# A change to a kernel

A Trainium2 kernel in raw Bass. Each change is traced through the code before it is run; then its result is given, and at the end why.

## The inputs

From the reference program:

~~~python
kernel_name = 'mk_adaln_attn_ffn_d1_seqx_r8_0e911f'
~~~

The reference program's inputs, by name, type and shape:

~~~text
x: float32 [32, 32, 128]
itok_B_0_15: int32 [32]
itok_B_0_2: int32 [32]
L0_cond_weights: float32 [16, 128, 128]
L0_cond_b: float32 [16, 128]
L0_attn_time_decay: float32 [128]
L0_attn_time_first: float32 [128]
L0_attn_time_mix_key: float32 [1, 1, 128]
L0_attn_time_mix_value: float32 [1, 1, 128]
L0_attn_time_mix_receptance: float32 [1, 1, 128]
L0_attn_w_key: float32 [128, 128]
L0_attn_w_value: float32 [128, 128]
L0_attn_w_receptance: float32 [128, 128]
L0_attn_w_output: float32 [128, 128]
L0_attn_rms_key: float32 [128]
L0_attn_rms_value: float32 [128]
L0_attn_rms_receptance: float32 [128]
L0_attn_rms_output: float32 [128]
L0_cond2_W1: float32 [128, 32]
L0_cond2_b1: float32 [32]
L0_cond2_v: float32 [32]
L0_ffn_shared_gate: float32 [128, 352]
L0_ffn_shared_up: float32 [128, 352]
L0_ffn_shared_down: float32 [352, 128]
L0_ffn_routed_gate: float32 [7, 128, 352]
L0_ffn_routed_up: float32 [7, 128, 352]
L0_ffn_routed_down: float32 [7, 352, 128]
L0_ffn_Wr: float32 [128, 7]
L0_ffn_routing_bias: float32 [7]
~~~

## The kernel

This version passes the check below. Parts that the changes do not touch are left out, as marked.

~~~python
from contextlib import ExitStack
import concourse.bass as bass
from concourse import mybir
ALU = mybir.AluOpType
ACT = mybir.ActivationFunctionType
AX_X = mybir.AxisListType.X
F32 = mybir.dt.float32
F32R = mybir.dt.float32r
BF16 = mybir.dt.bfloat16
I32 = mybir.dt.int32
P = 128
B, T, D = 32, 32, 128
SUBJECTS = 16
GATHER = {"vector": (0, 7), "scalar": (7, 14), "gpsimd": (14, 16)}
TILES = B * T // P
HALVES = 2
HB = B // HALVES
HT = TILES // HALVES
N = HB * T
TP = T + 1
HID = 352
CH = [(0, 128), (128, 128), (256, HID - 256)]
NCH = len(CH)
E_ROUTED = 7
E_ALL = E_ROUTED + 1
A_DIM = 32
GU = 2 * HID
PACK = GU + NCH * D
ROUND = 12582912.0
RMS_EPS = 1e-8
TINY = 1e-5
WIDE = 128
BIG = 1e30
COL = {n: i for i, n in enumerate(
    ["decay", "first", "mix_k", "mix_v", "mix_r", "rms_k", "rms_v", "rms_r", "rms_o"])}
def adaln_attention_ffn(nc, x, x_t, subject, prompt_type, cond, cols, attn_w, w1, b1_v,
                        router_w, router_b, experts, out):
    ctx = ExitStack()
    with ctx:
        def sb(name, shape, dt=F32):
            return ctx.enter_context(nc.sbuf_tensor(name, shape, dt))
        def sem(name):
            return ctx.enter_context(nc.semaphore(name))
# ... lines 44 to 48 left out
        vec = sb("vec", [P, len(COL)])
        aw = sb("aw", [P, 4, D])
# ... lines 51 to 57 left out
        ident = sb("ident", [P, P])
        ones = sb("ones", [P, P])
# ... lines 60 to 77 left out
        abs_sum = sb("abs_sum", [P, 4])
        w_mean = sb("w_mean", [P, 4])
        w_scale = sb("w_scale", [P, 4])
        w_back = sb("w_back", [P, 4])
        w_round = sb("w_round", [P, 4, D])
        w_clip = sb("w_clip", [P, 4, D])
        w_q = sb("w_q", [P, 4, D], BF16)
        h_pad = sb("h_pad", [P, HALVES, HB, TP])
        shifted = sb("shifted", [P, HALVES, 3, N])
        mixed = sb("mixed", [P, HALVES, 3, N])
        square = sb("square", [P, HALVES, 3, N])
        weighted = sb("weighted", [P, HALVES, 3, N])
# ... lines 90 to 107 left out
        x2 = sb("x2", [P, TILES, D])
# ... lines 109 to 130 left out
        acc_sb = square[:, :, 0, :]
        final = weighted[:].rearrange("p h m n -> p (h m n)")[:, 0:TILES * D].rearrange(
            "p (n d) -> p n d", n=TILES)
        ps = [ctx.enter_context(nc.psum_tensor(f"ps{i}", [P, 512], F32)) for i in range(8)]
        gate_ps, up_ps, bc_ps, acc_ps = ps[0:2], ps[2:4], ps[4:6], ps[6:8]
        def tiles(ap):
            return ap.rearrange("p (n c) -> p n c", n=HT)
        def steps(ap):
            return ap.rearrange("p (b t) -> p b t", t=T)
        def lane(ap, n):
            return ap.broadcast_to([P, n])
        names = """in_subj in_vec in_aw in_small in_x in_type in_cond stored
            const_ready zeros_ready zero_ready ident_ready one_less_done decay_done log_w_ready scan_ready abs_ready
            tot_ready w_mean_ready w_q_ready back_ready penalty_ready count_ready ptype_ready
            h_ps h_ready shift_ready mix_ready square_ready weighted_ready weighted_r weighted_t sumsq_ready
            meansq_ready rms_ready scale_ready scale_bc quant_ready proj_ready back_bc back_sb
            k_ready eps_ready val_ready newv_ready e2v_ready r_ready exp_r_ready dec_arg_ready new_arg_ready dec_ready new_ready
            old_arg_ready new_u_arg_ready e1_ready e2_ready lead_ready alpha_ready old_v_ready numerator_ready o_ready sq_o wo_ready wo_t sumsq_o meansq_o rms_o scale_o
            bc_o quant_o out_ps x2_ready x2_t_ps x2_t_ready w1_ps tanh_ready score_ps
            soft_arg exp_s blocks_ready pooled_ps y_ready y_hi_ready y_split logit_ps
            exp_l route_ready vec_step pool_step pool_in
            weight_split column_ready expert_used bc_ready yw_ready yw_hi_ready yw_split gu_ready silu_ready
            hid_ready hid_hi_ready hid_split acc_ready acc_out out_t out_ready""".split()
        s = {n: sem(n) for n in names}
        gathered = {k: sem("gathered_" + k) for k in GATHER}
        table = "a subject's number is a row of the table of subjects"
        def gather(name, engine, eng, copy):
            first, end = GATHER[name]
            eng.wait_ge(s["in_subj"], 16)
# ... lines 160 to 173 left out
        def _(sp):
            sp.dma_start(subj[:], subject).then_inc(s["in_subj"], 16)
            sp.dma_start(cond_all[:].rearrange("p s d -> p (s d)"), cond).then_inc(s["in_cond"], 16)
            x_half = x_ch[:].rearrange("p (h b) t -> p h (b t)", h=HALVES)
            sp.dma_start(x_half[:, 0, :], x_t[:, 0:N]).then_inc(in_xt[0], 16)
            sp.dma_start(aw[:].rearrange("p m d -> p (m d)"), attn_w).then_inc(s["in_aw"], 16)
            sp.dma_start(x_half[:, 1, :], x_t[:, N:]).then_inc(in_xt[1], 16)
            for g in range(4):
                sp.dma_start(ptype_i[32 * g:32 * g + 32, :],
                             prompt_type[g:g + 1, :].broadcast_to([32, TILES])
                             ).then_inc(s["in_type"], 16)
            sp.dma_start(x_tok[:], x.rearrange("b t d -> (b t) d").rearrange("(n p) d -> p n d", p=P)
                         ).then_inc(s["in_x"], 16)
            sp.dma_start(w1_sb[:], w1).then_inc(s["in_small"], 16)
            sp.dma_start(b1v[:], b1_v).then_inc(s["in_small"], 16)
            sp.dma_start(wr[:, 0:E_ROUTED], router_w).then_inc(s["in_small"], 16)
            sp.dma_start(rbias[:], router_b.broadcast_to([P, E_ROUTED])).then_inc(s["in_small"], 16)
            for k, (first, end) in GATHER.items():
                sp.wait_ge(gathered[k], HALVES * (end - first))
            for e in range(2):
                sp.dma_start(raw[:, e, :], experts[e]).then_inc(expert_in[e], 16)
            with sp.Fori(0, E_ALL // 2 - 1) as i:
                for b in range(2):
                    sp.wait_ge(s["weight_split"], i * 2 + (b + 1))
                    sp.dma_start(raw[:, b, :], experts[bass.ds(i * 2 + (b + 2), 1)].rearrange(
                        "e p n -> p (e n)")).then_inc(expert_in[b], 16)
            sp.wait_ge(s["out_ready"], 1)
            o_v = out.rearrange("b t d -> (b t) d").rearrange("(n p) d -> p n d", p=P)
            sp.dma_start(o_v[:, 0:HT, :], final[:, 0:HT, :]).then_inc(s["stored"], 16)
            sp.wait_ge(s["out_ready"], 2)
            sp.dma_start(o_v[:, HT:, :], final[:, HT:, :]).then_inc(s["stored"], 16)
            sp.wait_ge(s["stored"], 32)
        @block.gpsimd
        def _(pool):
            step = [0]
            def then(ins):
                step[0] += 1
                ins.then_inc(s["pool_step"], 1)
                pool.wait_ge(s["pool_step"], step[0])
            pool.memset(zeros[:], 0.0).then_inc(s["zeros_ready"], 1)
            pool.memset(ident[:], 0.0).then_inc(s["zero_ready"], 1)
            pool.wait_ge(s["zero_ready"], 1)
            pool.affine_select(out=ident[:], in_=ident[:], compare_op=ALU.not_equal, fill=1.0, base=0,
                               pattern=[[-1, P]], channel_multiplier=1).then_inc(s["ident_ready"], 1)
            pool.memset(ones[:], 1.0).then_inc(s["const_ready"], 1)
            pool.memset(zero_col[:], 0.0).then_inc(s["const_ready"], 1)
            pool.memset(wr[:, E_ROUTED:], 0.0).then_inc(s["const_ready"], 1)
            pool.memset(neg_half[:], -0.5).then_inc(s["const_ready"], 1)
            pool.memset(h_pad[:, :, :, 0:1], 0.0).then_inc(s["const_ready"], 1)
            pool.memset(k_pad[:, :, :, 0:1], 0.0).then_inc(s["const_ready"], 1)
            pool.memset(dec_pad[:, :, :, 0:1], 0.0).then_inc(s["const_ready"], 1)
            pool.memset(new_pad[:, :, :, 0:1], 0.0).then_inc(s["const_ready"], 1)
            pool.memset(newv_pad[:, :, :, 0:1], 0.0).then_inc(s["const_ready"], 1)
            pool.memset(blocks[:], 0.0).then_inc(s["const_ready"], 1)
            pool.wait_ge(s["const_ready"], 10)
            for g in range(4):
                then(pool.iota(diff[32 * g:32 * g + 32, :], pattern=[[1, T]], base=0,
# ... lines 231 to 245 left out
            def term(dst, kind, rows):
                then(pool.tensor_tensor(dst[:], is_kind[:, kind, :].unsqueeze(2).broadcast_to(shape),
                                        rows[:].unsqueeze(1).broadcast_to(shape), ALU.mult))
            term(mask, 0, below)
            term(mask_b, 1, above)
            then(pool.tensor_tensor(mask[:], mask[:], mask_b[:], ALU.add))
            term(mask_b, 2, other)
            then(pool.tensor_tensor(mask[:], mask[:], mask_b[:], ALU.add))
            pool.tensor_scalar(penalty[:], mask[:], BIG, -BIG, ALU.mult, ALU.add
                               ).then_inc(s["penalty_ready"], 1)
            for half in range(HALVES):
                pool.wait_ge(s["mix_ready"], 3 * half + 3)
                pool.tensor_tensor(weighted[:, half, 2, :], mixed[:, half, 2, :],
                                   vec[:, 7:8].broadcast_to([P, N]), ALU.mult
                                   ).then_inc(s["weighted_r"], 1)
            for half in range(HALVES):
                pool.wait_ge(s["meansq_ready"], half + 1)
                pool.tensor_tensor(stat[:, half, 1, :], stat[:, half, 0, :], neg_half[:], ALU.pow
                                   ).then_inc(s["rms_ready"], 1)
            def minus(dst, a, b, done):
                pool.tensor_tensor(dst, a, b, ALU.subtract).then_inc(s[done], 1)
            def wkv_args(half):
                old, new = eps[:, half, :, 0:T], eps[:, half, :, 1:TP]
                pool.wait_ge(s["eps_ready"], half + 1)
                minus(steps(dec_arg[:, half, :]), old, new, "dec_arg_ready")
                minus(steps(new_arg[:, half, :]), k_pad[:, half, :, 1:TP], new, "new_arg_ready")
                pool.wait_ge(s["new_u_arg_ready"], half + 1)
                minus(arg[:, half, 0, :], arg[:, half, 1, :], lead[:, half, :], "old_arg_ready")
            def values(half):
                pool.wait_ge(s["new_ready"], half + 1)
                pool.wait_ge(s["val_ready"], half + 1)
                pool.tensor_tensor(newv_pad[:, half, :, 1:TP], new_pad[:, half, :, 1:TP],
                                   steps(val[:, half, :]), ALU.mult).then_inc(s["newv_ready"], 1)
                pool.wait_ge(s["e2_ready"], half + 1)
                pool.tensor_tensor(prod[:, half, 2, :], e12[:, half, 1, :], val[:, half, :], ALU.mult
                                   ).then_inc(s["e2v_ready"], 1)
# ... lines 282 to 300 left out
            def split(e, pair, b):
                w = raw[:, b, :]
                pool.wait_ge(expert_in[b], (pair + 1) * 16)
                pool.tensor_tensor(w_hi[b][:], w, zero_col[:].broadcast_to([P, PACK]), ALU.add).then_inc(s["pool_in"], 1)
                pool.wait_ge(s["pool_in"], e + 1)
                pool.tensor_tensor(w_lo[b][:], w, w_hi[b][:].bitcast(F32), ALU.subtract
                                   ).then_inc(s["weight_split"], 1)
# ... lines 308 to 314 left out
        def _(act):
# ... lines 316 to 320 left out
            def per_half(f):
                for half in range(HALVES):
                    f(half)
            def shift(half):
                act.wait_ge(s["h_ready"], half + 1)
                act.wait_ge(s["one_less_done"], 1)
                for m in range(3):
                    act.activation(steps(shifted[:, half, m, :]), h_pad[:, half, :, 0:T], ACT.Identity,
                                   scale=one_less[:, m:m + 1]).then_inc(s["shift_ready"], 1)
            def squares(half):
                for m in range(3):
                    act.wait_ge(s["mix_ready"], 3 * half + m + 1)
                    act.activation(square[:, half, m, :], mixed[:, half, m, :], ACT.Square
                                   ).then_inc(s["square_ready"], 1)
# ... lines 335 to 337 left out
            def backs(half):
                for m in range(3):
                    act.wait_ge(s["back_bc"], 3 * half + m + 1)
                    act.activation(back[:, half, m, :], ps[4 * half][:], ACT.Copy
                                   ).then_inc(s["back_sb"], 1)
# ... lines 343 to 360 left out
            def weigh_o(half):
                act.wait_ge(s["o_ready"], half + 1)
                act.activation(square[:, half, 0, :], mixed_o[:, half, :], ACT.Square
                               ).then_inc(s["sq_o"], 1)
                act.activation(weighted[:, half, 0, :], mixed_o[:, half, :], ACT.Identity,
                               scale=vec[:, 8:9]).then_inc(s["wo_ready"], 1)
            per_half(weigh_o)
            def x2_copy(half):
                act.wait_ge(s["x2_t_ps"], half + 1)
                act.activation(x2_t[:, half, :], ps[4 * half + 1][:], ACT.Copy
                               ).then_inc(s["x2_t_ready"], 1)
            def score_tanh(half):
                act.wait_ge(s["w1_ps"], half + 1)
                act.wait_ge(s["in_small"], 64)
                act.activation(tanh_t[:, half, :], ps[4 * half + 2][0:A_DIM, :], ACT.Tanh,
                               bias=b1v[:, 0:1]).then_inc(s["tanh_ready"], 1)
            def softmax(half):
                act.wait_ge(s["soft_arg"], half + 1)
                act.activation(soft[:, half], scores[:, half], ACT.Exp).then_inc(s["exp_s"], 1)
# ... lines 380 to 385 left out
            def y_copy(half):
                act.wait_ge(s["pooled_ps"], half + 1)
                act.activation(y[:, half, :], ps[4 * half + 1][:], ACT.Copy).then_inc(s["y_ready"], 1)
                act.activation(y_hi[:, half, :], ps[4 * half + 1][:], ACT.Copy
                               ).then_inc(s["y_hi_ready"], 1)
# ... lines 391 to 394 left out
            def yw_high(n, b):
                act.wait_ge(s["yw_ready"], n + 1)
                act.activation(yw_hi[b][:], yw, ACT.Copy).then_inc(s["yw_hi_ready"], 1)
            def chunk(q, b, c):
                rows = CH[c][1]
                act.wait_ge(s["gu_ready"], q + 1)
                act.activation(silu[0:rows, b, :], gate_ps[b][0:rows, :], ACT.Silu
                               ).then_inc(s["silu_ready"], 1)
            def high(q, b, c):
                rows = CH[c][1]
                act.wait_ge(s["hid_ready"], q + 1)
                act.activation(hid_hi[c][0:rows, :], hid[0:rows, b, :], ACT.Copy
                               ).then_inc(s["hid_hi_ready"], 1)
            for c in range(NCH):
                chunk(c, c % 2, c)
                if c:
                    high(c - 1, (c - 1) % 2, c - 1)
            def body(i, last):
                for u in range(4):
                    for c in range(NCH):
                        k = NCH * u + c
                        if not (last and u == 3):
                            chunk(i * (4 * NCH) + (k + 3), (k + 3) % 2, c)
                        if last and u == 3 and c == 0:
                            act.wait_ge(s["acc_ready"], 1)
                        if not (last and u == 3 and c > 0):
                            high(i * (4 * NCH) + (k + 2), k % 2, (c + 2) % NCH)
                        if c == 0 and not (last and u >= 2):
                            yw_high(i * 4 + (u + 2), u % 2)
            with act.Fori(0, E_ALL // 2 - 1) as i:
                body(i, False)
            body(E_ALL // 2 - 1, True)
            for half in range(HALVES):
                act.wait_ge(*((s["acc_ready"], 1) if half == 0 else (s["expert_used"], E_ALL)))
                act.activation(acc_sb[:, half, :], acc_ps[half][:], ACT.Copy).then_inc(s["acc_out"], 1)
        @block.vector
        def _(v):
            step = [0]
            def then(ins):
                step[0] += 1
                ins.then_inc(s["vec_step"], 1)
                v.wait_ge(s["vec_step"], step[0])
            def weight_sums():
                v.wait_ge(s["in_aw"], 16)
                v.tensor_reduce(abs_sum[:], aw[:], AX_X, ALU.add, apply_absolute_value=True
                                ).then_inc(s["abs_ready"], 1)
            def note(ins):
                step[0] += 1
                ins.then_inc(s["vec_step"], 1)
                return step[0]
            gather("vector", mybir.EngineType.DVE, v, v.tensor_copy)
# ... lines 446 to 449 left out
            v.wait_ge(s["decay_done"], 1)
            v.tensor_scalar(log_w[:], decay[:], -1.0, None, ALU.mult).then_inc(s["log_w_ready"], 1)
            v.wait_ge(s["log_w_ready"], 1)
            v.wait_ge(s["const_ready"], 10)
            then(v.tensor_scalar(scan_w[:, :, 1:TP], h_pad[:, 0, :, 0:1].broadcast_to([P, HB, T]),
                                 log_w[:, 0:1], None, ALU.add))
            v.memset(scan_w[:, :, 0:1], -BIG).then_inc(s["scan_ready"], 1)
            def per_half(f):
                for half in range(HALVES):
                    f(half)
            def h_out(half):
                v.wait_ge(s["h_ps"], half + 1)
                v.tensor_tensor(h_pad[:, half, :, 1:TP], steps(ps[4 * half][:]),
                                cond_w[:, half * HB:(half + 1) * HB, D:D + 1].broadcast_to([P, HB, T]),
                                ALU.add).then_inc(s["h_ready"], 1)
            def mix(half):
                v.wait_ge(s["h_ready"], half + 1)
                for m in range(3):
                    v.wait_ge(s["shift_ready"], 3 * half + m + 1)
                    v.scalar_tensor_tensor(out=steps(mixed[:, half, m, :]), in0=h_pad[:, half, :, 1:TP],
                                           scalar=vec[:, 2 + m:3 + m], in1=steps(shifted[:, half, m, :]),
                                           op0=ALU.mult, op1=ALU.add).then_inc(s["mix_ready"], 1)
            def weigh(half):
                for m in range(2):
                    v.wait_ge(s["mix_ready"], 3 * half + m + 1)
                    v.tensor_scalar(weighted[:, half, m, :], mixed[:, half, m, :], vec[:, 5 + m:6 + m],
                                    None, ALU.mult).then_inc(s["weighted_ready"], 1)
            h_out(0)
            mix(0)
            v.wait_ge(s["tot_ready"], 1)
            v.tensor_scalar(w_mean[:], ps[7][:, 0:4], 1.0 / (D * D), TINY, ALU.mult, ALU.max
                            ).then_inc(s["w_mean_ready"], 1)
            h_out(1)
            weigh(0)
            mix(1)
            weigh(1)
            def mean_squares(half, n, sumsq, meansq_sem):
                v.wait_ge(sumsq[0], half + 1)
                v.tensor_scalar(stat[:, half, 0, 0:n], sumsq[1], 1.0 / D, RMS_EPS, ALU.mult, ALU.add
                                ).then_inc(meansq_sem, 1)
            def peaks(half, n, turned):
                for m in range(n // HT):
                    v.wait_ge(turned, n // HT * half + m + 1)
                    last = v.tensor_reduce(stat[:, half, 2, HT * m:HT * m + HT],
                                           tiles(ps[4 * half + 1 + m][:]), AX_X, ALU.max,
                                           apply_absolute_value=True)
                then(last)
            def scale_rows(half, n, rms_sem, back_w, done):
                st = stat[:, half]
                v.wait_ge(rms_sem, half + 1)
                then(v.tensor_tensor(st[:, 3, 0:n], st[:, 2, 0:n], st[:, 1, 0:n], ALU.mult))
                then(v.tensor_scalar(st[:, 4, 0:n], st[:, 3, 0:n], TINY, None, ALU.max))
                then(v.reciprocal(st[:, 5, 0:n], st[:, 4, 0:n]))
                v.scalar_tensor_tensor(out=st[:, 6, 0:n], in0=st[:, 1, 0:n], scalar=127.0,
                                       in1=st[:, 5, 0:n], op0=ALU.mult, op1=ALU.mult).then_inc(done, 1)
                v.tensor_tensor(st[:, 7, 0:n].rearrange("p (m n) -> p m n", n=HT),
                                st[:, 4, 0:n].rearrange("p (m n) -> p m n", n=HT), back_w,
                                ALU.mult).then_inc(done, 1)
            def quantise_weights():
                v.wait_ge(s["w_mean_ready"], 1)
                then(v.reciprocal(w_scale[:], w_mean[:]))
                v.tensor_scalar(w_back[:], w_mean[:], 1.0 / 127.0, None, ALU.mult).then_inc(s["back_ready"], 1)
                for m in range(4):
                    last = v.tensor_scalar(w_round[:, m, :], aw[:, m, :], w_scale[:, m:m + 1], ROUND,
                                           ALU.mult, ALU.add)
                then(last)
                then(v.tensor_scalar(w_clip[:], w_round[:], -ROUND, 1.0, ALU.add, ALU.min))
                v.tensor_scalar(w_q[:], w_clip[:], -1.0, None, ALU.max).then_inc(s["w_q_ready"], 1)
            for half in range(HALVES):
                mean_squares(half, 3 * HT, (s["sumsq_ready"], ps[4 * half][:, 0:3 * HT]),
                             s["meansq_ready"])
                peaks(half, 3 * HT, s["weighted_t"])
                if half == 0:
                    quantise_weights()
            v.wait_ge(s["back_ready"], 1)
            for half in range(HALVES):
                scale_rows(half, 3 * HT, s["rms_ready"],
                           w_back[:, 0:3].unsqueeze(2).broadcast_to([P, 3, HT]), s["scale_ready"])
            def quantise(half):
                got = [0] * 3
                for m in range(4):
                    if m < 3:
                        v.wait_ge(s["scale_bc"], 3 * half + m + 1)
                        v.wait_ge(*((s["weighted_ready"], 2 * half + m + 1) if m < 2 else
                                    (s["weighted_r"], half + 1)))
                        got[m] = note(v.tensor_tensor(scaled[:, half, m, :], weighted[:, half, m, :],
                                                      ps[4 * half + 1 + m][:], ALU.mult))
                    if m:
                        v.wait_ge(s["vec_step"], got[m - 1])
                        v.tensor_scalar(quant[:, half, m - 1, :], scaled[:, half, m - 1, :], ROUND, -ROUND,
                                        ALU.add, ALU.add).then_inc(s["quant_ready"], 1)
# ... lines 541 to 589 left out
            def wkv_quotient(half, divisor):
                pr = prod[:, half]
                v.wait_ge(s["vec_step"], divisor)
                then(v.reciprocal(pr[:, 0, :], pr[:, 3, :]))
                v.wait_ge(s["numerator_ready"], half + 1)
                v.tensor_tensor(mixed_o[:, half, :], pr[:, 1, :], pr[:, 0, :], ALU.mult
                                ).then_inc(s["o_ready"], 1)
            def mean_squares_o(half):
                mean_squares(half, HT, (s["sumsq_o"], ps[4 * half][:, 0:HT]), s["meansq_o"])
            def scale_rows_o(half):
                scale_rows(half, HT, s["rms_o"], w_back[:, 3:4].unsqueeze(2).broadcast_to([P, 1, HT]),
                           s["scale_o"])
            def quantise_o(half):
                v.wait_ge(s["bc_o"], half + 1)
                then(v.tensor_tensor(scaled[:, half, 0, :], weighted[:, half, 0, :],
                                     ps[4 * half + 2][:], ALU.mult))
                v.tensor_scalar(quant[:, half, 0, :], scaled[:, half, 0, :], ROUND, -ROUND,
                                ALU.add, ALU.add).then_inc(s["quant_o"], 1)
            def residual(half):
                v.wait_ge(s["out_ps"], half + 1)
                v.wait_ge(s["in_x"], 16)
                for n in range(HT):
                    t = half * HT + n
                    last = v.scalar_tensor_tensor(out=x2[:, t, :], in0=ps[4 * half + 3][:, n * D:(n + 1) * D],
                                                  scalar=stat[:, half, 7, n:n + 1], in1=x_tok[:, t, :],
                                                  op0=ALU.mult, op1=ALU.add)
                last.then_inc(s["x2_ready"], 1)
# ... lines 617 to 658 left out
            def y_low(half):
                v.wait_ge(s["y_hi_ready"], half + 1)
                v.tensor_tensor(y_lo[:, half, :], y[:, half, :], y_hi[:, half, :].bitcast(F32),
                                ALU.subtract).then_inc(s["y_split"], 1)
# ... lines 663 to 665 left out
            def over(k):
                return gt[:, k, :].unsqueeze(2).broadcast_to(wide)
# ... lines 668 to 678 left out
            def largest(k, probs):
                then(v.tensor_reduce(gt[:, k, :], ge[:, probs], AX_X, ALU.max))
                then(v.tensor_tensor(ge[:, 4], ge[:, probs], over(k), ALU.is_equal))
                return note(v.tensor_tensor(ge[:, 4], ge[:, 4], rk, ALU.mult))
            def place(k, ranked):
                v.wait_ge(s["vec_step"], ranked)
                then(v.tensor_reduce(gt[:, 2 + k, :], ge[:, 4], AX_X, ALU.max))
                return note(v.tensor_tensor(ge[:, 5 + 2 * k], rk, over(2 + k), ALU.is_equal))
# ... lines 687 to 695 left out
            def yw_product(n, b):
                v.wait_ge(s["bc_ready"], n - 1)
                v.wait_ge(s["yw_split"], n - 1)
                v.tensor_tensor(yw, y[:, b, :], bc_ps[b][:], ALU.mult).then_inc(s["yw_ready"], 1)
            def yw_low(n, b):
                v.wait_ge(s["yw_hi_ready"], n - 1)
                v.tensor_tensor(yw_lo[b][:], yw, yw_hi[b][:].bitcast(F32), ALU.subtract
                                ).then_inc(s["yw_split"], 1)
            def product(q, b, c):
                rows = CH[c][1]
                v.wait_ge(s["silu_ready"], q + 1)
                if not isinstance(q, int) or q > 1:
                    v.wait_ge(s["hid_split"], q - 1)
                v.tensor_tensor(hid[0:rows, b, :], silu[0:rows, b, :], up_ps[b][0:rows, :], ALU.mult
                                ).then_inc(s["hid_ready"], 1)
            def low(q, b, c):
                rows = CH[c][1]
                v.wait_ge(s["hid_hi_ready"], q + 1)
                v.tensor_tensor(hid_lo[c][0:rows, :], hid[0:rows, b, :],
                                hid_hi[c][0:rows, :].bitcast(F32), ALU.subtract
                                ).then_inc(s["hid_split"], 1)
            def column(e, half):
                v.tensor_copy(route_col[:, half, :].unsqueeze(2),
                              route[:, half * HT:(half + 1) * HT, bass.ds(e - 1, 1)]
                              ).then_inc(s["column_ready"], 1)
# ... lines 721 to 728 left out
            low(0, 0, 0)
            v.wait_ge(s["vec_step"], second)
            route_weights()
            column(1, 0)
            product(2, 0, 2)
            low(1, 1, 1)
            def body(i, last):
                for u in range(4):
                    for c in range(NCH):
                        k = NCH * u + c
                        if not (last and u == 3):
                            product(i * (4 * NCH) + (k + 3), (k + 3) % 2, c)
                        if c == 0 and not (last and u >= 2):
                            yw_product(i * 4 + (u + 2), u % 2)
                            if not (last and u >= 1):
                                column(i * 2 + (u + 3) // 2, (u + 3) % 2)
                        if c == 1 and not (last and u >= 2):
                            yw_low(i * 4 + (u + 2), u % 2)
                        if not (last and u == 3 and c > 0):
                            low(i * (4 * NCH) + (k + 2), k % 2, (c + 2) % NCH)
            with v.Fori(0, E_ALL // 2 - 1) as i:
                body(i, False)
            body(E_ALL // 2 - 1, True)
            for half in range(HALVES):
                v.wait_ge(s["out_t"], half + 1)
                v.tensor_tensor(final[:, half * HT:(half + 1) * HT, :], tiles(ps[half][:]),
                                x2[:, half * HT:(half + 1) * HT, :], ALU.add
                                ).then_inc(s["out_ready"], 1)
        @block.tensor
        def _(pe):
            def per_half(f):
                for half in range(HALVES):
                    f(half)
            def spread(bank, column):
                for n in range(HT):
                    last = pe.transpose(bank[:, n * P:(n + 1) * P], lane(column(n), P), ident[:])
                return last
            def keep_warm(bank, count):
                for _ in range(count):
                    pe.matmul(bank[:], zeros[:, 0:P], zeros[:], start=True, stop=True)
            pe.wait_ge(s["zeros_ready"], 1)
            keep_warm(ps[6], 15)
            def cond_product(half):
                pe.wait_ge(in_xt[half], 16)
                for k, (first, end) in GATHER.items():
                    pe.wait_ge(gathered[k], (half + 1) * (end - first))
                for j in reversed(range(HB)):
                    b, j0 = half * HB + j, max(0, j + 1 - WIDE // T)
                    last = pe.matmul(ps[4 * half][:, j0 * T:(j + 1) * T], cond_w[:, b, 0:D],
                                     x_ch[:, half * HB + j0:b + 1, :], start=True, stop=True)
                last.then_inc(s["h_ps"], 1)
            cond_product(0)
            pe.wait_ge(s["abs_ready"], 1)
            pe.wait_ge(s["const_ready"], 10)
            pe.matmul(ps[7][:, 0:4], ones[:], abs_sum[:], start=True, stop=True).then_inc(s["tot_ready"], 1)
            cond_product(1)
            pe.wait_ge(s["ident_ready"], 1)
            def sum_squares(bank, column, squares):
                for n in range(HT):
                    at = column + n
                    last = pe.matmul(bank[:, at:at + WIDE], squares[:, n * P:(n + 1) * P],
                                     ones[:, 0:WIDE], start=True, stop=True)
                return last
            def turn(half):
                for m in range(3):
                    pe.wait_ge(s["square_ready"], 3 * half + m + 1)
                    last = sum_squares(ps[4 * half], m * HT, square[:, half, m, :])
                    if m == 2:
                        last.then_inc(s["sumsq_ready"], 1)
                    pe.wait_ge(*((s["weighted_ready"], 2 * half + m + 1) if m < 2 else
                                 (s["weighted_r"], half + 1)))
                    for n in range(HT):
                        last = pe.transpose(ps[4 * half + 1 + m][:, n * P:(n + 1) * P],
                                            weighted[:, half, m, n * P:(n + 1) * P], ident[:])
                    last.then_inc(s["weighted_t"], 1)
            turn(0)
            pe.wait_ge(s["w_mean_ready"], 1)
            turn(1)
            pe.wait_ge(s["meansq_ready"], 1)
            keep_warm(ps[0], 8)
            def scale_out(half):
                pe.wait_ge(s["scale_ready"], 2 * half + 2)
                for m in range(3):
                    spread(ps[4 * half + 1 + m],
                           lambda n: stat[:, half, 6, m * HT + n:m * HT + n + 1]
                           ).then_inc(s["scale_bc"], 1)
            per_half(scale_out)
            def project(half):
                pe.wait_ge(s["w_q_ready"], 1)
                for m in range(3):
                    if m:
# ... lines 820 to 823 left out
                    pe.matmul(ps[4 * half + 1 + m][:], w_q[:, m, :], quant[:, half, m, :],
                              start=True, stop=True).then_inc(s["proj_ready"], 1)
            per_half(project)
            def turn_o(half):
                pe.wait_ge(s["sq_o"], half + 1)
                sum_squares(ps[4 * half], 0, square[:, half, 0, :]).then_inc(s["sumsq_o"], 1)
                pe.wait_ge(s["wo_ready"], half + 1)
                for n in range(HT):
                    last = pe.transpose(ps[4 * half + 1][:, n * P:(n + 1) * P],
                                        weighted[:, half, 0, n * P:(n + 1) * P], ident[:])
                last.then_inc(s["wo_t"], 1)
            def scale_out_o(half):
                pe.wait_ge(s["scale_o"], 2 * half + 2)
                spread(ps[4 * half + 2], lambda n: stat[:, half, 6, n:n + 1]).then_inc(s["bc_o"], 1)
            def project_o(half):
                pe.wait_ge(s["quant_o"], half + 1)
                for n in range(HT):
                    last = pe.matmul(ps[4 * half + 3][:, n * D:(n + 1) * D],
                                     quant[:, half, 0, n * P:(n + 1) * P], w_q[:, 3, :],
                                     start=True, stop=True)
                last.then_inc(s["out_ps"], 1)
            def x2_turn(half):
                pe.wait_ge(s["x2_ready"], half + 1)
                for n in range(HT):
                    last = pe.transpose(ps[4 * half + 1][:, n * P:(n + 1) * P], x2[:, half * HT + n, :],
                                        ident[:])
                last.then_inc(s["x2_t_ps"], 1)
            def score(half):
                pe.wait_ge(s["in_small"], 64)
                pe.wait_ge(s["x2_t_ready"], half + 1)
                pe.matmul(ps[4 * half + 2][0:A_DIM, :], w1_sb[:], x2_t[:, half, :], start=True, stop=True
                          ).then_inc(s["w1_ps"], 1)
            def score_rows(half):
                pe.wait_ge(s["tanh_ready"], half + 1)
                pe.matmul(ps[4 * half][:], b1v[:, 1:2].broadcast_to([A_DIM, P]), tanh_t[:, half, :],
                          start=True, stop=True).then_inc(s["score_ps"], 1)
            def pooled(half):
                pe.wait_ge(s["blocks_ready"], half + 1)
                for n in range(HT):
                    last = pe.matmul(ps[4 * half + 1][:, n * P:(n + 1) * P], x2[:, half * HT + n, :],
                                     blocks[:, half, n, :], start=True, stop=True)
                last.then_inc(s["pooled_ps"], 1)
# ... lines 866 to 898 left out
            def spread_route(n, half):
                pe.wait_ge(s["column_ready"], n - 1)
                spread(bc_ps[half], lambda t: route_col[:, half, t:t + 1]).then_inc(s["bc_ready"], 1)
            def three(bank, lhs, rhs, start, stop):
                for k, (a, b) in enumerate(((0, 0), (0, 1), (1, 0))):
                    last = pe.matmul(bank, lhs[a], rhs[b], start=start and k == 0, stop=stop and k == 2,
                                     skip_group_check=not start)
                return last
            def gate_up(buf, w, half, c, up_in):
                at, rows = CH[c]
                three(gate_ps[buf][0:rows, :], (w_hi[w][:, at:at + rows], w_lo[w][:, at:at + rows]),
                      (y_hi[:, half, :], y_lo[:, half, :]), True, True)
                at += HID
                three(up_ps[buf][0:rows, :], (w_hi[w][:, at:at + rows], w_lo[w][:, at:at + rows]),
                      up_in, True, True).then_inc(s["gu_ready"], 1)
            def down(w, half, c, stop):
                rows = CH[c][1]
                at = GU + c * D
                return three(acc_ps[half][:], (w_hi[w][0:rows, at:at + D], w_lo[w][0:rows, at:at + D]),
                             (hid_hi[c][0:rows, :], hid_lo[c][0:rows, :]), False, stop)
            pe.wait_ge(s["y_split"], 1)
            pe.wait_ge(s["weight_split"], 1)
            for c in range(NCH):
                if c == 2:
                    pe.wait_ge(s["hid_ready"], 1)
                gate_up(c % 2, 0, 0, c, (y_hi[:, 0, :], y_lo[:, 0, :]))
            def body(i, last_body):
                for u in range(4):
                    w, half = u // 2, u % 2
                    final_unit = last_body and u == 3
                    nw, nhalf = ((u + 1) // 2) % 2, (u + 1) % 2
                    for c in range(NCH):
                        q = NCH * u + c
                        if not final_unit:
                            if c == 0:
                                pe.wait_ge(s["weight_split"], i * 2 + ((u + 1) // 2 + 1))
                                pe.wait_ge(s["yw_split"], i * 4 + (u + 1))
                            pe.wait_ge(s["hid_ready"], i * (4 * NCH) + (q + 2))
                            gate_up((q + 3) % 2, nw, nhalf, c, (yw_hi[nhalf][:], yw_lo[nhalf][:]))
                        if c == 0 and not (last_body and u >= 2):
                            pe.wait_ge(s["yw_ready"], i * 4 + (u + 1))
                            spread_route(i * 4 + (u + 2), u % 2)
                        pe.wait_ge(s["hid_split"], i * (4 * NCH) + (q + 1))
                        done = last_body and u >= 2 and c == NCH - 1
                        last = down(w, half, c, done)
                        if u % 2 == 1 and c == NCH - 1:
                            last.then_inc(s["expert_used"], 1)
                        elif done:
                            last.then_inc(s["acc_ready"], 1)
            with pe.Fori(0, E_ALL // 2 - 1) as i:
                body(i, False)
            body(E_ALL // 2 - 1, True)
            def out_turn(half):
                pe.wait_ge(s["acc_out"], half + 1)
                for n in range(HT):
                    last = pe.transpose(ps[half][:, n * P:(n + 1) * P], acc_sb[:, half, n * P:(n + 1) * P],
                                        ident[:])
                last.then_inc(s["out_t"], 1)
            per_half(out_turn)
def kernel(**inputs):
    import numpy as np
    import concourse.bacc as bacc
    from concourse.bass_utils import run_bass_kernel_spmd as run
    a = {k: np.asarray(v) for k, v in inputs.items()}
    attn = [a["L0_attn_" + n] for n in ("w_key", "w_value", "w_receptance", "w_output")]
    def experts_of(kind):
        return np.concatenate([a["L0_ffn_shared_" + kind][None], a["L0_ffn_routed_" + kind]])
    down = experts_of("down")
    padded = np.zeros((E_ALL, NCH * P, D), down.dtype)
    padded[:, :HID] = down
    arrays = {
        "x": a["x"],
        "x_t": a["x"].reshape(B * T, D).T,
        "subject": a["itok_B_0_15"].reshape(1, B),
        "prompt_type": a["itok_B_0_2"].reshape(TILES, 4).T,
        "cond": np.concatenate([a["L0_cond_weights"], a["L0_cond_b"][:, :, None]], axis=2
                               ).transpose(1, 0, 2).reshape(D, SUBJECTS * (D + 1)),
        "cols": np.stack([a["L0_attn_" + n].reshape(D) for n in (
            "time_decay", "time_first", "time_mix_key", "time_mix_value", "time_mix_receptance",
            "rms_key", "rms_value", "rms_receptance", "rms_output")], axis=1),
        "attn_w": np.concatenate([w.T for w in attn], axis=1),
        "w1": a["L0_cond2_W1"],
        "b1_v": np.stack([a["L0_cond2_b1"], a["L0_cond2_v"]], axis=1),
        "router_w": a["L0_ffn_Wr"],
        "router_b": a["L0_ffn_routing_bias"].reshape(1, E_ROUTED),
        "experts": np.concatenate(
            [experts_of("gate"), experts_of("up"),
             padded.reshape(E_ALL, NCH, P, D).transpose(0, 2, 1, 3).reshape(E_ALL, P, NCH * D)], axis=2),
    }
    nc = bacc.Bacc("TRN2", target_bir_lowering=False, num_devices=1)
    feed, args = {}, []
    for name, value in arrays.items():
        value = np.ascontiguousarray(value)
        feed["in_" + name] = value
        args.append(nc.dram_tensor("in_" + name, value.shape, mybir.dt.from_np(value.dtype),
                                   kind="ExternalInput").ap())
    out = nc.dram_tensor("out_0", (B, T, D), F32, kind="ExternalOutput").ap()
    adaln_attention_ffn(nc, *args, out)
    return run(nc, [feed], core_ids=[0]).results[0]["out_0"]
~~~

## The check

Each version is built for the chip and then run in the instruction-level simulator with its race detector on. The run must end, and the outputs must be finite and agree with the reference within bounds. A version can fail by a data race, a semaphore race, a deadlock, NaN or inf, wrong values, a read of memory that it has not written, or a refusal by the build. The simulator fills memory that was never written with NaN and refuses most reads of bytes that still belong to an earlier tile.

## Change 1, to the kernel above

~~~diff
--- before.py
+++ after.py
@@ -142,7 +142,7 @@
         names = """in_subj in_vec in_aw in_small in_x in_type in_cond stored
             const_ready zeros_ready zero_ready ident_ready one_less_done decay_done log_w_ready scan_ready abs_ready
             tot_ready w_mean_ready w_q_ready back_ready penalty_ready count_ready ptype_ready
-            h_ps h_ready shift_ready mix_ready square_ready weighted_ready weighted_r weighted_t sumsq_ready
+            h_ps h_ready shift_ready mix_ready square_ready weighted_ready weighted_vr weighted_t sumsq_ready
             meansq_ready rms_ready scale_ready scale_bc quant_ready proj_ready back_bc back_sb
             k_ready eps_ready val_ready newv_ready e2v_ready r_ready exp_r_ready dec_arg_ready new_arg_ready dec_ready new_ready
             old_arg_ready new_u_arg_ready e1_ready e2_ready lead_ready alpha_ready old_v_ready numerator_ready o_ready sq_o wo_ready wo_t sumsq_o meansq_o rms_o scale_o
@@ -150,7 +150,7 @@
             soft_arg exp_s blocks_ready pooled_ps y_ready y_hi_ready y_split logit_ps
             exp_l route_ready vec_step pool_step pool_in
             weight_split column_ready expert_used bc_ready yw_ready yw_hi_ready yw_split gu_ready silu_ready
-            hid_ready hid_hi_ready hid_split acc_ready acc_out out_t out_ready""".split()
+            hid_ready hid_hi_ready hid_split acc_ready acc_out acc_out_v out_t out_ready""".split()
         s = {n: sem(n) for n in names}
         gathered = {k: sem("gathered_" + k) for k in GATHER}
         table = "a subject's number is a row of the table of subjects"
@@ -201,8 +201,10 @@
             o_v = out.rearrange("b t d -> (b t) d").rearrange("(n p) d -> p n d", p=P)
             sp.dma_start(o_v[:, 0:HT, :], final[:, 0:HT, :]).then_inc(s["stored"], 16)
             sp.wait_ge(s["out_ready"], 2)
-            sp.dma_start(o_v[:, HT:, :], final[:, HT:, :]).then_inc(s["stored"], 16)
-            sp.wait_ge(s["stored"], 32)
+            sp.dma_start(o_v[:, HT:HT + HT // 2, :], final[:, HT:HT + HT // 2, :]).then_inc(s["stored"], 16)
+            sp.wait_ge(s["out_ready"], 3)
+            sp.dma_start(o_v[:, HT + HT // 2:, :], final[:, HT + HT // 2:, :]).then_inc(s["stored"], 16)
+            sp.wait_ge(s["stored"], 48)
         @block.gpsimd
         def _(pool):
             step = [0]
@@ -254,10 +256,11 @@
             pool.tensor_scalar(penalty[:], mask[:], BIG, -BIG, ALU.mult, ALU.add
                                ).then_inc(s["penalty_ready"], 1)
             for half in range(HALVES):
-                pool.wait_ge(s["mix_ready"], 3 * half + 3)
-                pool.tensor_tensor(weighted[:, half, 2, :], mixed[:, half, 2, :],
-                                   vec[:, 7:8].broadcast_to([P, N]), ALU.mult
-                                   ).then_inc(s["weighted_r"], 1)
+                for m in (1, 2):
+                    pool.wait_ge(s["mix_ready"], 3 * half + m + 1)
+                    pool.tensor_tensor(weighted[:, half, m, :], mixed[:, half, m, :],
+                                       vec[:, 5 + m:6 + m].broadcast_to([P, N]), ALU.mult
+                                       ).then_inc(s["weighted_vr"], 1)
             for half in range(HALVES):
                 pool.wait_ge(s["meansq_ready"], half + 1)
                 pool.tensor_tensor(stat[:, half, 1, :], stat[:, half, 0, :], neg_half[:], ALU.pow
@@ -424,9 +427,9 @@
             with act.Fori(0, E_ALL // 2 - 1) as i:
                 body(i, False)
             body(E_ALL // 2 - 1, True)
-            for half in range(HALVES):
-                act.wait_ge(*((s["acc_ready"], 1) if half == 0 else (s["expert_used"], E_ALL)))
-                act.activation(acc_sb[:, half, :], acc_ps[half][:], ACT.Copy).then_inc(s["acc_out"], 1)
+            act.activation(acc_sb[:, 0, :], acc_ps[0][:], ACT.Copy).then_inc(s["acc_out"], 1)
+            act.wait_ge(s["expert_used"], E_ALL)
+            act.activation(acc_sb[:, 1, 0:N // 2], acc_ps[1][:, 0:N // 2], ACT.Copy).then_inc(s["acc_out"], 1)
         @block.vector
         def _(v):
             step = [0]
@@ -470,15 +473,21 @@
                                            scalar=vec[:, 2 + m:3 + m], in1=steps(shifted[:, half, m, :]),
                                            op0=ALU.mult, op1=ALU.add).then_inc(s["mix_ready"], 1)
             def weigh(half):
-                for m in range(2):
-                    v.wait_ge(s["mix_ready"], 3 * half + m + 1)
-                    v.tensor_scalar(weighted[:, half, m, :], mixed[:, half, m, :], vec[:, 5 + m:6 + m],
-                                    None, ALU.mult).then_inc(s["weighted_ready"], 1)
-            h_out(0)
-            mix(0)
+                v.wait_ge(s["mix_ready"], 3 * half + 1)
+                v.tensor_scalar(weighted[:, half, 0, :], mixed[:, half, 0, :], vec[:, 5:6],
+                                None, ALU.mult).then_inc(s["weighted_ready"], 1)
             v.wait_ge(s["tot_ready"], 1)
             v.tensor_scalar(w_mean[:], ps[7][:, 0:4], 1.0 / (D * D), TINY, ALU.mult, ALU.max
                             ).then_inc(s["w_mean_ready"], 1)
+            v.wait_ge(s["w_mean_ready"], 1)
+            then(v.reciprocal(w_scale[:], w_mean[:]))
+            v.tensor_scalar(w_back[:], w_mean[:], 1.0 / 127.0, None, ALU.mult).then_inc(s["back_ready"], 1)
+            for m in range(4):
+                last = v.tensor_scalar(w_round[:, m, :], aw[:, m, :], w_scale[:, m:m + 1], ROUND,
+                                       ALU.mult, ALU.add)
+            rounded = note(last)
+            h_out(0)
+            mix(0)
             h_out(1)
             weigh(0)
             mix(1)
@@ -505,22 +514,14 @@
                 v.tensor_tensor(st[:, 7, 0:n].rearrange("p (m n) -> p m n", n=HT),
                                 st[:, 4, 0:n].rearrange("p (m n) -> p m n", n=HT), back_w,
                                 ALU.mult).then_inc(done, 1)
-            def quantise_weights():
-                v.wait_ge(s["w_mean_ready"], 1)
-                then(v.reciprocal(w_scale[:], w_mean[:]))
-                v.tensor_scalar(w_back[:], w_mean[:], 1.0 / 127.0, None, ALU.mult).then_inc(s["back_ready"], 1)
-                for m in range(4):
-                    last = v.tensor_scalar(w_round[:, m, :], aw[:, m, :], w_scale[:, m:m + 1], ROUND,
-                                           ALU.mult, ALU.add)
-                then(last)
-                then(v.tensor_scalar(w_clip[:], w_round[:], -ROUND, 1.0, ALU.add, ALU.min))
-                v.tensor_scalar(w_q[:], w_clip[:], -1.0, None, ALU.max).then_inc(s["w_q_ready"], 1)
             for half in range(HALVES):
                 mean_squares(half, 3 * HT, (s["sumsq_ready"], ps[4 * half][:, 0:3 * HT]),
                              s["meansq_ready"])
                 peaks(half, 3 * HT, s["weighted_t"])
                 if half == 0:
-                    quantise_weights()
+                    v.wait_ge(s["vec_step"], rounded)
+                    then(v.tensor_scalar(w_clip[:], w_round[:], -ROUND, 1.0, ALU.add, ALU.min))
+                    v.tensor_scalar(w_q[:], w_clip[:], -1.0, None, ALU.max).then_inc(s["w_q_ready"], 1)
             v.wait_ge(s["back_ready"], 1)
             for half in range(HALVES):
                 scale_rows(half, 3 * HT, s["rms_ready"],
@@ -530,8 +531,8 @@
                 for m in range(4):
                     if m < 3:
                         v.wait_ge(s["scale_bc"], 3 * half + m + 1)
-                        v.wait_ge(*((s["weighted_ready"], 2 * half + m + 1) if m < 2 else
-                                    (s["weighted_r"], half + 1)))
+                        v.wait_ge(*((s["weighted_vr"], 2 * half + m) if m else
+                                    (s["weighted_ready"], half + 1)))
                         got[m] = note(v.tensor_tensor(scaled[:, half, m, :], weighted[:, half, m, :],
                                                       ps[4 * half + 1 + m][:], ALU.mult))
                     if m:
@@ -749,11 +750,16 @@
             with v.Fori(0, E_ALL // 2 - 1) as i:
                 body(i, False)
             body(E_ALL // 2 - 1, True)
-            for half in range(HALVES):
-                v.wait_ge(s["out_t"], half + 1)
-                v.tensor_tensor(final[:, half * HT:(half + 1) * HT, :], tiles(ps[half][:]),
-                                x2[:, half * HT:(half + 1) * HT, :], ALU.add
-                                ).then_inc(s["out_ready"], 1)
+            def add_residual(turned, first, end):
+                v.wait_ge(s["out_t"], turned)
+                half = first // HT
+                v.tensor_tensor(final[:, first:end, :], tiles(ps[half][:])[:, first % HT:first % HT + end - first, :],
+                                x2[:, first:end, :], ALU.add).then_inc(s["out_ready"], 1)
+            add_residual(1, 0, HT)
+            v.wait_ge(s["expert_used"], E_ALL)
+            v.tensor_copy(acc_sb[:, 1, N // 2:], acc_ps[1][:, N // 2:]).then_inc(s["acc_out_v"], 1)
+            add_residual(2, HT, HT + HT // 2)
+            add_residual(3, HT + HT // 2, TILES)
         @block.tensor
         def _(pe):
             def per_half(f):
@@ -773,15 +779,16 @@
                 for k, (first, end) in GATHER.items():
                     pe.wait_ge(gathered[k], (half + 1) * (end - first))
                 for j in reversed(range(HB)):
+                    if half == 0 and j == HB // 2:
+                        pe.wait_ge(s["abs_ready"], 1)
+                        pe.wait_ge(s["const_ready"], 10)
+                        pe.matmul(ps[7][:, 0:4], ones[:], abs_sum[:], start=True, stop=True
+                                  ).then_inc(s["tot_ready"], 1)
                     b, j0 = half * HB + j, max(0, j + 1 - WIDE // T)
                     last = pe.matmul(ps[4 * half][:, j0 * T:(j + 1) * T], cond_w[:, b, 0:D],
                                      x_ch[:, half * HB + j0:b + 1, :], start=True, stop=True)
                 last.then_inc(s["h_ps"], 1)
-            cond_product(0)
-            pe.wait_ge(s["abs_ready"], 1)
-            pe.wait_ge(s["const_ready"], 10)
-            pe.matmul(ps[7][:, 0:4], ones[:], abs_sum[:], start=True, stop=True).then_inc(s["tot_ready"], 1)
-            cond_product(1)
+            per_half(cond_product)
             pe.wait_ge(s["ident_ready"], 1)
             def sum_squares(bank, column, squares):
                 for n in range(HT):
@@ -795,8 +802,8 @@
                     last = sum_squares(ps[4 * half], m * HT, square[:, half, m, :])
                     if m == 2:
                         last.then_inc(s["sumsq_ready"], 1)
-                    pe.wait_ge(*((s["weighted_ready"], 2 * half + m + 1) if m < 2 else
-                                 (s["weighted_r"], half + 1)))
+                    pe.wait_ge(*((s["weighted_vr"], 2 * half + m) if m else
+                                 (s["weighted_ready"], half + 1)))
                     for n in range(HT):
                         last = pe.transpose(ps[4 * half + 1 + m][:, n * P:(n + 1) * P],
                                             weighted[:, half, m, n * P:(n + 1) * P], ident[:])
@@ -922,6 +929,11 @@
                 if c == 2:
                     pe.wait_ge(s["hid_ready"], 1)
                 gate_up(c % 2, 0, 0, c, (y_hi[:, 0, :], y_lo[:, 0, :]))
+            def out_turn(half, first, end):
+                for n in range(first, end):
+                    last = pe.transpose(ps[half][:, n * P:(n + 1) * P], acc_sb[:, half, n * P:(n + 1) * P],
+                                        ident[:])
+                last.then_inc(s["out_t"], 1)
             def body(i, last_body):
                 for u in range(4):
                     w, half = u // 2, u % 2
@@ -938,6 +950,9 @@
                         if c == 0 and not (last_body and u >= 2):
                             pe.wait_ge(s["yw_ready"], i * 4 + (u + 1))
                             spread_route(i * 4 + (u + 2), u % 2)
+                        if final_unit and c == NCH - 1:
+                            pe.wait_ge(s["acc_out"], 1)
+                            out_turn(0, 0, HT)
                         pe.wait_ge(s["hid_split"], i * (4 * NCH) + (q + 1))
                         done = last_body and u >= 2 and c == NCH - 1
                         last = down(w, half, c, done)
@@ -948,13 +963,10 @@
             with pe.Fori(0, E_ALL // 2 - 1) as i:
                 body(i, False)
             body(E_ALL // 2 - 1, True)
-            def out_turn(half):
-                pe.wait_ge(s["acc_out"], half + 1)
-                for n in range(HT):
-                    last = pe.transpose(ps[half][:, n * P:(n + 1) * P], acc_sb[:, half, n * P:(n + 1) * P],
-                                        ident[:])
-                last.then_inc(s["out_t"], 1)
-            per_half(out_turn)
+            pe.wait_ge(s["acc_out"], 2)
+            out_turn(1, 0, HT // 2)
+            pe.wait_ge(s["acc_out_v"], 1)
+            out_turn(1, HT // 2, HT)
 def kernel(**inputs):
     import numpy as np
     import concourse.bacc as bacc
~~~

### Trace

1. The diff in order.
- Names: `weighted_r` becomes `weighted_vr`; `acc_out_v` is new.
- sync: the second half of `final` is stored in two DMAs, gated by `out_ready` 2 and 3; `stored` is awaited at 48.
- gpsimd: weighs m = 1 and 2 into `weighted`, four increments of `weighted_vr`.
- scalar tail: copies `acc_ps[0]` with no wait just before it, then columns 0:256 of `acc_ps[1]` after `expert_used` 8.
- vector: `weigh` does m = 0 only; the `w_mean`, `w_scale`, `w_back`, `w_round` work moves before `h_out(0)`; `w_clip` and `w_q` stay after `peaks(0)`, behind `rounded`.
- vector `quantise` and tensor `turn`: new semaphore and counts.
- vector tail: three residual adds and a copy of columns 256:512 of `acc_ps[1]`.
- tensor: the `ps[7]` sum moves into `cond_product(0)`; `out_turn(0, 0, HT)` moves into the last unit; half 1 turns in two pieces.

2. `weighted_vr` counts. The gpsimd order gives half 0 m1 → 1, m2 → 2, half 1 m1 → 3, m2 → 4. Both consumers wait `2 * half + m`: 1, 2, 3, 4. `weighted_ready` rises to 1 and 2, and the consumers wait `half + 1`. The `mix_ready` waits are 2, 3, 5, 6, matching products m = 1, 2 of each half. The columns are `vec[:, 6:7]` and `vec[:, 7:8]`, which are rms_v and rms_r as before. All operands are SBUF, so gpsimd may use them. The counts agree.

3. Can the early `tot_ready` wait deadlock? Vector now waits on it before `h_out(0)`. Tensor reaches the `ps[7]` matmul at j = 8 after `in_xt[0]`, `gathered`, `abs_ready` 1 and `const_ready` 10. No printed vector line from `h_out(0)` on calls `weight_sums()`, so its call lies in the unprinted lines before; the gather body is unprinted too. Nothing that the matmul awaits comes from `h_out`. `ps[7]` is a different bank from `ps[0]`, and each matmul has its own start and stop, so the reversed overlapping writes in `ps[0]` are undisturbed. The next writer of `ps[7]` is `turn(1)`, behind `pe.wait_ge(s["w_mean_ready"], 1)`. This place holds.

4. Weight rounding. `then(v.reciprocal(...))` waits before `w_scale` is read, and `w_mean_ready` precedes both of its readers. `rounded = note(last)` records the step of the fourth `w_round`; `peaks(0)` ends in a `then`, whose wait is one higher, and `v.wait_ge(s["vec_step"], rounded)` follows. The Trainium skill describes the VectorE queue as strict FIFO. `back_ready` is still awaited before `w_back` is used. Removing `quantise_weights` drops its `w_mean_ready` wait, which reappears at the new location.

5. Is `acc_ps[0]` complete when scalar copies it? The loop copy is gone, but `body(3, True)` contains `if last and u == 3 and c == 0: act.wait_ge(s["acc_ready"], 1)`. Tensor raises `acc_ready` at u = 2, c = 2, the last `down` for half 0. Scalar then performs `high` for q = 47 and the copy. The u = 3 `down` calls write `ps[7]`, while the copy reads `ps[6]`. That wait covers the copy.

6. Early `out_turn(0, 0, HT)`. It runs in tensor at u = 3, c = 2, after `acc_out` 1 and before `hid_split` 48. Scalar's copy needs `hid_ready` 48 through `high(47)`; vector's `product(47)` is at u = 2, c = 2, and `low(47)` follows `hid_hi_ready` 48. Neither needs the final `down`, so no cycle exists. The target `ps[0]` is `gate_ps[0]`; its last reader is the Silu of q = 46, earlier on scalar than the copy that raises `acc_out`. The q = 47 Silu reads `ps[1]`, also before that increment.

7. Who reads `ps[7]` at the tail? `expert_used` rises twice in each of four bodies, reaching 8 = `E_ALL` with the final `down`. Scalar then issues `act.wait_ge(s["expert_used"], E_ALL)` and reads `acc_ps[1][:, 0:N // 2]`. Vector issues `v.wait_ge(s["expert_used"], E_ALL)` and reads `acc_ps[1][:, N // 2:]`. `acc_ps[1]` is `ps[7]` for both, over all 128 partitions. Columns 0:256 and 256:512 fp32 are bytes 0:1024 and 1024:2048 of the same 2 KiB bank.

8. Does anything order those two reads? Scalar's increment is `acc_out`, which vector awaits nowhere at this point; vector's is `acc_out_v`, which only tensor awaits. `add_residual(1, 0, HT)` before vector's wait needs only `out_t` 1, and that is raised before the final `down`. It might delay vector, but it is no edge. The Trainium skill, in its PSUM page, says two different engines on the same bank and 32-partition quadrant collide, a scalar read beside a vector read included, even at disjoint columns. Splitting by columns therefore gives no protection. This is a fault.

9. The next bank is `ps[1]`. Tensor waits `acc_out` 2 and writes its columns 0:256, raising `out_t` to 2. It then waits `acc_out_v` 1 and writes columns 256:512. Vector's `add_residual(2, HT, HT + HT // 2)` waits `out_t` 2 and reads columns 0:256. Does `acc_out_v` protect that read? It is raised by the `tensor_copy` before the read, so it may already be 1 when tensor arrives. The second pair of transposes can then write `ps[1]` while vector reads it. The old code raised `out_t` only after all four transposes of a bank, so this overlap is new. It is a second conflict, a tensor write against a vector read in one bank and the same quadrants.

10. The remainder. In `add_residual`, first = 4, end = 6 slices tiles 0:2 of `ps[1]`, and first = 6 slices 2:4; shapes match `x2` and `final`. `out_t` reaches 3 and the waits are 1, 2, 3. `out_ready` reaches 3 before the third store; slices 4:6 and 6:8 complete the output. `stored` totals 48. `final` covers `weighted[:, 0, 0:2, :]`, and the new gpsimd writes there were awaited by vector in `quantise`. The fp32 `acc_sb` columns are written by scalar (0:256) and vector (256:512) before their transposes read them, behind `acc_out` 2 and `acc_out_v` 1.

11. Weighing. No deadlock, missing write or wrong value shows in the printed lines, and the front half of the change holds. The tail leaves two bank conflicts unordered: `ps[7]`, scalar read with vector read, released by the same `expert_used` 8; then `ps[1]`, tensor write with vector read. The first is met earlier; the second is a write against a read, with tensor's wait met by an increment that precedes the read. The forecast is a data race through a PSUM bank conflict at the tail. The residual doubt is whether disjoint columns of a bank are reported.

Verdict before the run: it fails with a data race (chance of passing: 8 in 100).

### Result

The version failed with a data race.

~~~text
PsumBankConflict: PSUM bank conflict (core 0): Activation READ(ps7) and the earlier DVE READ(ps7) both use PSUM bank 7, partitions 0-31, and nothing orders them: the earlier instruction is DVE instruction #313 and engine Activation is only synchronized with DVE instructions through #311.
Prior Instruction I-1351 : DVE TensorCopy wait:S[expert_used]>=8 out=[dt.float32@square_set+1792:[[3072, 128], [1, 256]]] in=[dt.float32@ps7_set+256:[[512, 128], [1, 256]]]  update:S[acc_out_v]++1
Current Instruction I-665 : ACT Activation wait:S[expert_used]>=8 out=[dt.float32@square_set+1536:[[3072, 128], [1, 256]]] in=[dt.float32@ps7_set:[[512, 128], [1, 256]], 0, 1, 0] func=ActivationFunctionType.Copy  update:S[acc_out]++1
~~~

## Trying a fix

Steps 7 and 8 found this: I-665 is the scalar copy of `ps7` columns 0:256, I-1351 the vector copy of 256:512, both released by `expert_used` 8. Vector must also await `acc_out` 2. Step 9's `ps[1]` overlap needs tensor to await `out_ready` 2.

~~~diff
--- before.py
+++ after.py
@@ -758,4 +758,5 @@
             add_residual(1, 0, HT)
             v.wait_ge(s["expert_used"], E_ALL)
+            v.wait_ge(s["acc_out"], 2)
             v.tensor_copy(acc_sb[:, 1, N // 2:], acc_ps[1][:, N // 2:]).then_inc(s["acc_out_v"], 1)
             add_residual(2, HT, HT + HT // 2)
@@ -967,4 +968,5 @@
             out_turn(1, 0, HT // 2)
             pe.wait_ge(s["acc_out_v"], 1)
+            pe.wait_ge(s["out_ready"], 2)
             out_turn(1, HT // 2, HT)
 def kernel(**inputs):
~~~

`acc_out` 2 orders the two reads of `ps7`; `out_ready` 2 ends vector's read of `ps[1]` before tensor writes it again. Scalar's second copy awaits no vector tail work, and `add_residual(2, ...)` needs only `out_t` 2, raised before tensor's new wait, so no cycle forms. The third `out_ready` increment follows `out_t` 3 and hence that wait. The remaining risk is a fault elsewhere that the first report hid. Chance of passing: 92 in 100.

The patched version passed the check.

The pass confirms the two waits together; neither ran alone, and the patched version was not run on a chip. The patch cures both conflicts. It gives up the overlap of the two `ps7` copies and that of vector's `add_residual(2, ...)` with tensor's last two transposes. Turning the last quarter into `ps[2]`, last read by vector's `product` for q = 46, and letting `add_residual(3, ...)` read it there would keep the second overlap. Both engines still copy, and three stores remain.

## Why change 1 failed

The deciding rule is in the Trainium skill's PSUM page: two different engines must not touch one bank and quadrant together, two reads and disjoint columns included. Before the change, scalar alone copied `ps7`, and `out_t` rose only after all four transposes of a bank.

A chip would be harmed when the reads overlap, which one shared release makes likely (not run). The measurements on that page for such overlaps report `PSUM_COLLISION`, status 1004 and mostly wrong data in the colliding reads.

The trace in hindsight. The forecast was right. Steps 7 and 8 decided it, and the message confirms them. Step 3 rests partly on left-out lines for where `weight_sums()` is called. Step 9's second conflict is real in the printed code but is not in the message, and no run tested it alone. The patched version does not have it, because tensor awaits `out_ready` 2 before its last transposes into `ps[1]`. The result settles step 11's doubt: disjoint columns of a bank are reported.

To carry over. When a PSUM evacuation is split between ScalarE and VectorE, or a bank is drained in pieces while TensorE still fills it, check order by bank and quadrant; disjoint columns, or reads on both sides, do not make it safe.
